# A change to a kernel

A Trainium2 kernel in raw Bass. Each change is traced through the code before it is run; then its result is given, and at the end why.

## The inputs

From the reference program:

~~~python
kernel_name = 'mk_gnn_resnorm_d1_gnn_r32_bc9e4c'
_drawn_inputs = setup_inputs
def setup_inputs(seed: int=0):
    np.random.seed(seed)
    _w = jnp.asarray
    def _rec_inputs():
        import jax
        import jax.numpy as jnp
        _gk = jax.random.key(seed)
        x = -2.02e-05 + 0.1 * jax.random.normal(jax.random.fold_in(_gk, 1), (50000, 64), jnp.float32)
        src = jax.random.randint(jax.random.fold_in(_gk, 2), (50000,), 0, 50000, jnp.int32)
        dst = jnp.minimum((50000 * jax.random.uniform(jax.random.fold_in(_gk, 3), (50000,)) ** 2.0).astype(jnp.int32), 49999)
        _o = jnp.argsort(dst, stable=True)
        src = src[_o]
        dst = dst[_o]
        edge_type_20 = jax.random.randint(jax.random.fold_in(_gk, 12), (50000,), 0, 20, jnp.int32)
        return (x, src, dst, edge_type_20)
    x, src, dst, edge_type_20 = _rec_inputs()
    def _L0_gnn_setup():
        import jax, jax.numpy as jnp
        import numpy as np
        N_ENT = 3125
        N_REL = 20
        N_EDGE = 31250
        C = 64
        N_HOPS = 2
        EPS = 1e-12
        def _agg(ent, rel, head, tail, etype, fc_w, fc_b):
            n = ent.shape[0]
            a_input = jnp.concatenate([ent[head], ent[tail]], axis=-1)
            e_input = jnp.sum((a_input @ fc_w.T + fc_b) * rel[etype], axis=-1)
            e = jax.nn.leaky_relu(e_input, negative_slope=0.2)
            m = jax.ops.segment_max(e, head, num_segments=n)
            exp_e = jnp.exp(e - m[head])
            denom = jax.ops.segment_sum(exp_e, head, num_segments=n)
            alpha = exp_e / denom[head]
            agg = jax.ops.segment_sum(ent[tail] * alpha[:, None], head, num_segments=n)
            return agg + ent
        key = jax.random.key(seed)
        k1, k2, k3, k4, k5 = jax.random.split(key, 5)
        entity_emb = jax.random.normal(k1, (N_ENT, C), dtype=jnp.float32) * 0.1
        relation_emb = jax.random.normal(k2, (N_REL, C), dtype=jnp.float32) * 0.1
        edge_index = jax.random.randint(k3, (2, N_EDGE), 0, N_ENT, dtype=jnp.int64)
        edge_type = jax.random.randint(k4, (N_EDGE,), 0, N_REL, dtype=jnp.int64)
        fc_w = jax.random.normal(k5, (C, 2 * C), dtype=jnp.float32) * (1.0 / np.sqrt(2 * C))
        fc_b = jnp.zeros((C,), dtype=jnp.float32)
        return {'entity_emb': entity_emb, 'relation_emb': relation_emb, 'edge_index': edge_index, 'edge_type': edge_type, 'fc_w': fc_w, 'fc_b': fc_b}
    _L0_gnn_all = _L0_gnn_setup()
    _L0_gnn_in = {k: v for k, v in _L0_gnn_all.items() if k in ('relation_emb', 'fc_w', 'fc_b')}
    del _L0_gnn_all
    return {'x': x, 'src': src, 'dst': dst, 'edge_type_20': edge_type_20, 'L0_gnn_relation_emb': _L0_gnn_in['relation_emb'], 'L0_gnn_fc_w': _L0_gnn_in['fc_w'], 'L0_gnn_fc_b': _L0_gnn_in['fc_b']}
def setup_inputs(seed=0):
    import zlib
    import numpy as np
    out = dict(_drawn_inputs(seed))
    spreads = {'L0_gnn_fc_b': (0.0, 0.8)}
    factors = {'L0_gnn_relation_emb': 3.756, 'L0_gnn_fc_w': 4.319}
    for name, (base, spread) in spreads.items():
        noise = np.random.default_rng([zlib.crc32(name.encode()), seed]).standard_normal(out[name].shape)
        drawn = base * np.exp(spread * noise) if base else spread * noise
        out[name] = jnp.asarray(drawn.astype(out[name].dtype))
    for name, factor in factors.items():
        out[name] = (out[name] * factor).astype(out[name].dtype)
    return out
~~~

## The kernel

This version passes the check below. Parts that the changes do not touch are left out, as marked.

~~~python
import struct
from contextlib import ExitStack
import concourse.bass as bass
from concourse import mybir
F32, F16, I32, U32 = mybir.dt.float32, mybir.dt.float16, mybir.dt.int32, mybir.dt.uint32
ALU = mybir.AluOpType
ACT = mybir.ActivationFunctionType
AX = mybir.AxisListType
P = 128
BIG = 1.0e30
FAR = 4.0e6
SB, SF = 16, 512
FB = 9
MID = 25088
LOWEST = 30 * 128
STEPS = tuple((m, bit) for m in range(1, SB + 1) for bit in range(m - 1, -1, -1))
class Link:
    def __init__(self, eng, sem):
        self.eng, self.sem, self.base = eng, sem, 0
        self.plain()
    def enter(self, i, per):
        self.i, self.per, self.n = i, per, 0
    def plain(self):
        self.i, self.per, self.n = 0, 0, 0
    def leave(self, steps):
        assert self.per == 0 or self.n == self.per, (self.n, self.per)
        self.base += steps * self.n
        self.plain()
    def __call__(self, ins, meanwhile=None):
        ins.then_inc(self.sem, 1)
        self.n += 1
        if meanwhile:
            meanwhile()
        self.eng.wait_ge(self.sem, self.base + self.n + self.i * self.per)
def build_gnn(nc, x, src, dst, etype, rel, fc_w, fc_b, out):
    N, C = x.shape
    E = src.shape[0]
    R = rel.shape[0]
    K = 14
    T = 2 * K * -(-max(N, E) // (P * 2 * K))
    NCH = T // K
    G = K // 2
    NPAD = P * T
    HI = NPAD // P
    CO = C + 1
    B0 = CO
    A0 = CO + R
    WT, WE = CO + R, CO + 2 * R
    full, rest = (E // T, E % T)
    PN, KN = 125, 16
    TN = N // PN
    NCN = TN // KN
    PS = 120
    assert E == N and HI <= 512 and full == P - 1 and PN * NCN * KN == N and NCN % 2 and NCN < NCH
    LO, HB, HH = 512, 4, NPAD // 512
    SP_ = NPAD // SF
# ... lines 57 to 59 left out
    def dram(name, shape, dt=F32):
        return nc.dram_tensor(name, shape, dt, kind="Internal").ap()
# ... lines 62 to 68 left out
    with ctx:
        def sb(name, shape, dt=F32):
            return ctx.enter_context(nc.sbuf_tensor(name, shape, dt))
        def pb(name, shape, dt=F32):
            return ctx.enter_context(nc.psum_tensor(name, shape, dt))
        def sem(name):
            return ctx.enter_context(nc.semaphore(name))
# ... lines 76 to 82 left out
        iota_r = sb("iota_r", [P, R])
# ... lines 84 to 86 left out
        before = sb("before", [P, P])
        lastp = sb("lastp", [P, P])
        step_p = sb("step_p", [P, P])
        after = sb("after", [P, P])
# ... lines 91 to 95 left out
        V = sb("V", [CO, 2 * R])
        eps = sb("eps", [P, 1])
        AE = sb("AE", [P, R, T])
# ... lines 99 to 138 left out
        first_end = sb("first_end", [P, T])
# ... lines 140 to 144 left out
        def carve(*dims):
            n = 1
            for d in dims:
                n *= d
            a = area[:, taken[0]:taken[0] + n]
            taken[0] += n
            names = "abcd"[:len(dims)]
            return a.rearrange(f"p ({' '.join(names)}) -> p {' '.join(names)}", **dict(zip(names[1:], dims[1:])))
# ... lines 153 to 158 left out
        rowO = carve(2, K, WE)
# ... lines 160 to 163 left out
        xr = carve(2, KN, WE)
        xc = carve(2, KN, C)
        nsq = carve(KN, C)
        KS = 16
# ... lines 168 to 178 left out
        typ = sb("typ", [P, K, R])
# ... lines 180 to 183 left out
        ex = sb("ex", [P, 2, K])
        decay = sb("decay", [P, CO, K + 1])
        XI = sb("XI", [P, CO, K + 1])
        SM = sb("SM", [P, CO + 1, K + 1])
        S, mb = SM[:, 0:CO, :], SM[:, CO, :]
        cap = sb("cap", [P, CO + 1, K])
        capm = sb("capm", [P, K])
        part = sb("part", [P, CO + 1])
        first = sb("first", [P, CO + 1])
        ss = sb("ss", [P, K])
        rs = sb("rs", [P, K])
        mean = sb("mean", [P, K])
        rd = sb("rd", [P, K])
# ... lines 197 to 209 left out
        KT = 4
        psR = [pb(f"psR{b}", [P, 512]) for b in range(2)]
# ... lines 212 to 218 left out
        held = flatT[:, 0:K * C].rearrange("p (k c) -> p k c", c=C)
        held_A = flatT[:, 0:K * R].rearrange("p (k r) -> p k r", r=R)
        held_typ = flatT[:, K * R:2 * K * R].rearrange("p (k r) -> p k r", r=R)
        held_part = flatT[:, 1024 - CO - 1:1024]
        small = flatT[:, 1024:1536]
        held_end, small = small[:, 0:T], small[:, T:]
        held_rd, held_rs, held_mean, held_iota, held_first, held_last = (
            small[:, a:a + n] for a, n in ((0, K), (K, K), (2 * K, K), (3 * K, R), (3 * K + R, R), (3 * K + 2 * R, R)))
        held_ex = psP[:, 1, 512 - 2 * K:512].rearrange("p (n k) -> p n k", n=2)
        held_decay = psP[:, :, :].rearrange("p n x -> p (n x)")[:, 0:CO * (K + 1)].rearrange("p (c k) -> p c k", k=K + 1)
        assert K * C <= 1024 - CO - 1 and 3 * K + 3 * R + T <= 512 and CO * (K + 1) <= 1024 - 2 * K
        s_src = sem("heads_loaded")
        s_load = sem("inputs_loaded")
        s_set = sem("more_constants_made")
        s_x = [sem(f"x_loaded{b}") for b in range(2)]
        s_clean = sem("pads_set")
        s_const = sem("constants_made")
        s_dve = sem("vector_chain")
# ... lines 237 to 257 left out
        s_digc = sem("tail_digits_copied")
# ... lines 259 to 272 left out
        s_cen = sem("node_rows_centred")
# ... lines 274 to 276 left out
        s_node = sem("node_rows_ready")
# ... lines 278 to 281 left out
        s_v = sem("rows_for_projection")
# ... lines 283 to 305 left out
        NPL = NN2
        assert NCN == 2 * NPL + 1 and NCH >= NCN + 3 and NPL + 2 == NP2
        def steps(eng, body, n, at=0):
            body(at, True)
            with eng.Fori(at + 1, n) as i:
                body(i, False)
        def cols(j, n=K):
            return bass.ds(j * n, n)
        node_halves = ((0, PS), (PS, PN))
        def turns(step):
            m, bit = STEPS[step]
            return m > FB and bit in (m - 1, FB - 1)
        KEYS_AT, KEYS_END = {}, 0
# ... lines 319 to 324 left out
        NODE_HALVES = [min(2 * NCN, 12 + n * 38 // 13) for n in range(14)]
        MORE = (T - 2 * NPL * KS) // 2
        assert 2 * MORE == T - 2 * NPL * KS and 0 <= MORE <= KS // 2
        def counted(j, static):
            return (j * (KS + MORE), KS + MORE) if static else (j * KS + 2 * MORE, KS)
        NST, NST2 = 2 * 16, 2 * 2 * 16
        @block.sync
        def _(sp):
            sp.wait_ge(s_clean, 1)
            for n, a in enumerate((src, dst, etype)):
                sp.dma_start(raw[0:full, n, :], a[0:full * T].rearrange("(p t) -> p t", t=T)).then_inc(s_load if n else s_src, 16)
                sp.dma_start(raw[full:P, n, 0:rest], a[full * T:E].rearrange("(p t) -> p t", p=1)).then_inc(s_load if n else s_src, 16)
            sp.dma_start(w_sb[:, :], fc_w).then_inc(s_load, 16)
            with nc.allow_non_contiguous_dma(reason="a small transposed weight"):
# ... lines 339 to 347 left out
            def x_in(j, b):
                for lo, hi in node_halves:
                    sp.dma_start(xs[lo:hi, b, :, :], xv[lo:hi, cols(j, KN), :]).then_inc(s_x[b], 16)
            def store(j, b):
                sp.wait_ge(s_nb, j + 1)
                for lo, hi in node_halves:
                    sp.dma_start(r0v[lo:hi, cols(j, KN), :], nR[lo:hi, b, :, :]).then_inc(s_nst[b], 16)
            x_in(0, 0)
            x_in(1, 1)
            def nodes(i, static):
                store(i * 2, 0)
                x_in(i * 2 + 2, 0)
                store(i * 2 + 1, 1)
                x_in(i * 2 + 3, 1)
# ... lines 362 to 377 left out
            def rows_in(j, b):
                for lo, hi in node_halves:
                    sp.dma_start(xr[lo:hi, b, :, :], r0v[lo:hi, cols(j, KN), :]).then_inc(s_x2[b], 16)
            def node_out(j, b):
                sp.wait_ge(s_node, j + 1)
                for to, of in ((r1v, xr), (ov, xc)):
                    for lo, hi in node_halves:
                        sp.dma_start(to[lo:hi, cols(j, KN), :], of[lo:hi, b, :, :]).then_inc(s_n2[b], 16)
            rows_in(0, 0)
            rows_in(1, 1)
            sp.wait_ge(s_digc, 1)
            sp.dma_start(tail_digits.rearrange("(c q) d p -> q c d p", c=4), digitsT[:, :, :, :]).then_inc(s_digs, 16)
            re = rows1[0:NPAD, :].rearrange("(p t) w -> p t w", t=T)
            xe = head_xs.rearrange("(p t) c -> p t c", t=T)
            def head_x(j, b):
                sp.wait_ge(s_xc, j + 1)
                sp.sem_inc(s_turn_sp, 1)
                sp.dma_start(xe[:, cols(j), :], rowX[:, b, :, :]).then_inc(s_xst[b], 16)
            def dump(j, b):
                sp.wait_ge(s_out, j + 1)
                sp.sem_inc(s_turn_sp, 1)
                sp.dma_start(re[:, cols(j), :], rowO[:, b, :, :]).then_inc(s_dump[b], 16)
            def first_hop(i, static):
                for b in range(2):
                    j = i * 2 + b
                    head_x(j, b)
                    if not (static and b == 0):
                        dump(j - 1, 1 - b)
                    node_out(j, b)
                    if b == 0 or not (isinstance(i, int) and i == NPL - 1):
                        sp.wait_ge(s_n2[b], NST2 * (i + 1))
                        rows_in(j + 2, b)
# ... lines 410 to 414 left out
            def digits_in(j, b):
                if not (isinstance(j, int) and j < 2):
                    sp.wait_ge(s_hot, j - 1)
                sp.dma_start(tail_d[:, b, :, :, :].rearrange("p k d q -> p (k d q)"),
                             tail_digits[cols(j), :, :].rearrange("k d q -> (k d q)").partition_broadcast(P)
                             ).then_inc(s_digl[b], 16)
# ... lines 421 to 435 left out
            def heads(i, static):
                for b in range(2):
                    j = i * 2 + b
                    sp.wait_ge(s_idx, NCH + j + 1)
                    sp.dma_start(rowH[:, b, :, :], re[:, cols(j), :]).then_inc(s_hl[b], 16)
                    sp.dma_start(rowX[:, b, :, :], xe[:, cols(j), :]).then_inc(s_hl[b], 16)
                    if not (isinstance(i, int) and i >= NPL):
                        digits_in(j + 4, b)
# ... lines 444 to 492 left out
            def gather(j, b, n, tab, to):
                for k in range(K):
                    pool.indirect_dma_start(
                        out=to[:, b, k, 0:tab.shape[1]], out_offset=None, in_=tab,
                        in_offset=bass.IndirectOffsetOnAxis(ap=gi[:, b, n, k:k + 1].bitcast(U32), axis=0),
                    ).then_inc(s_gat[b], 16)
# ... lines 499 to 503 left out
            def both(i, static):
                for b in range(2):
                    pool.wait_ge(s_idx, i * 2 + b + 1)
                    pool.sem_inc(s_turn, 1)
                    gather(i * 2 + b, b, 0, rows0, rowH)
                    gather(i * 2 + b, b, 1, rows0, rowT)
# ... lines 510 to 526 left out
            def tails(j, b):
                pool.wait_ge(s_idx, NCH + j + 1)
                pool.sem_inc(s_turn, 1)
                gather(j, b, 1, rows1, rowT)
            def write(j, b):
                pool.wait_ge(s_row, j + 1)
                pool.sem_inc(s_turn, 1)
                for k in range(K):
                    pool.indirect_dma_start(
                        out=out, out_offset=bass.IndirectOffsetOnAxis(ap=place[:, b, k:k + 1].bitcast(U32), axis=0),
                        in_=rowO[:, b, k, 0:C], in_offset=None, bounds_check=N - 1, oob_is_err=False,
                    ).then_inc(s_wr[b], 16)
            tails(0, 0)
            tails(1, 1)
            def pair(i, static):
                for b in range(2):
                    tails(i * 2 + b + 2, b)
                    write(i * 2 + b, b)
# ... lines 545 to 555 left out
        def _(pe):
            te = nc.tensor
            pe.wait_ge(s_const, 18)
            def weights():
                pe.wait_ge(s_load, 16 * 10)
                pe.wait_ge(s_set, 9)
                te.matmul(psM[0:C, 0:R], w_sb[:, C:2 * C], relT[:, :], start=True, stop=True).then_inc(s_bc, 1)
                te.matmul(psM[0:C, R:2 * R], w_sb[:, 0:C], relT[:, :], start=True, stop=True).then_inc(s_bc, 1)
                te.matmul(psM[:, 2 * R:3 * R], bias_rep[:, :], relT[:, :], start=True, stop=True).then_inc(s_bc, 1)
            def transposes(row, n, parts, w, tr):
                for t in range(0, n, KT):
                    for k in range(t, min(t + KT, n)):
                        te.transpose(psT[0:w, t // KT, (k - t) * P:(k - t) * P + parts], row(k),
                                            ident[0:parts, 0:parts])
                    pe.drain().then_inc(tr, 1)
            def products(n, parts, w, pr):
                half = -(-n // 2)
                for k in range(n):
                    te.matmul(psP[0:parts, k // half, (k % half) * w:(k % half + 1) * w],
                                     vT[:, k * P:k * P + parts], V[:, 0:w], start=True, stop=True)
                pe.drain().then_inc(pr, 1)
            def node_transposes(j):
                pe.wait_ge(s_x[j % 2], 32 * (j // 2 + 1))
                if j > 0:
                    pe.wait_ge(s_ntc, j)
                for t in range(0, KN, KT):
                    for k in range(t, t + KT):
                        last = te.transpose(psT[0:C, t // KT, (k - t) * P:(k - t) * P + PN], xs[0:PN, j % 2, k, :],
                                            ident[0:PN, 0:PN])
                    last.then_inc(s_ntr, 1)
            def node_products(j):
                pe.wait_ge(s_ntc, j + 1)
                if j > 0:
                    pe.wait_ge(s_nb, j)
                products(KN, PN, 2 * R, s_npr)
            def node_half(n):
                if n % 2 == 0:
                    node_transposes(n // 2)
                else:
                    node_products(n // 2)
            def turn_edges(step, turned):
                pe.wait_ge(s_key, turned)
                for c in range(SF // P):
                    last = te.transpose(psK[:, c * P:(c + 1) * P], keys[KEYS_AT[step]][:, c * P:(c + 1) * P], ident[:, :])
                last.then_inc(s_keyT, 1)
                pe.wait_ge(s_kind, turned)
                for c in range(SF // P):
                    last = te.matmul(psY[:, c * P:(c + 1) * P], kinds[:, c * P:(c + 1) * P], ident_h[:, :],
                                     start=True, stop=True)
                last.then_inc(s_kindT, 1)
# ... lines 606 to 623 left out
            def project(j, b):
                pe.wait_ge(s_v, j + 1)
                pe.sem_inc(s_turn_pe, 1)
                transposes(lambda k: rowO[:, b, k, 0:CO], K, P, CO, s_tr)
                pe.wait_ge(s_trc, j + 1)
                if not (isinstance(j, int) and j == 0):
                    pe.wait_ge(s_out, j)
                products(K, P, 2 * R, s_pr)
            def count(j, static, half):
                t0, n = counted(j, static)
                s0 = t0 if static else 2 * MORE
                for k in range(KS // 2) if half == 0 else range(KS // 2, n):
                    pe.wait_ge(s_sgn, t0 + k + 1)
                    te.matmul(psC, sign_lo[:, (s0 + k) % KS, :], sign_hi[:, (s0 + k) % KS, :],
                              start=static and t0 + k == 0, stop=True, skip_group_check=True)
                    pe.drain().then_inc(s_cnt, 1)
# ... lines 640 to 660 left out
            def first_hop(i, static):
                for b in range(2):
                    count(i * 2 + b, static, 0)
                    project(i * 2 + b, b)
                    count(i * 2 + b, static, 1)
# ... lines 666 to 669 left out
            pe.wait_ge(s_map, 2)
            te.matmul(psR[1][:, 0:HI], step_p[:, :], totals[:, :], start=True, stop=True).then_inc(s_mapd, 1)
            project(NCN - 1, 0)
            pe.wait_ge(s_map, 3)
# ... lines 674 to 676 left out
            for h in range(2):
                pe.wait_ge(s_mat, 4 + 3 * h + 1)
                te.matmul(psM[:, 0:P], ones[:, :], dg[:, 0, :], start=True, stop=True).then_inc(s_bc, 1)
                pe.wait_ge(s_mat, 4 + 3 * h + 2)
                te.transpose(psM[:, P:2 * P], sx[:, :], ident[:, :]).then_inc(s_bc, 1)
                pe.wait_ge(s_mat, 4 + 3 * h + 3)
                te.matmul(psR[0][:, 0:CO], sxT[:, :], S[:, :, K], start=True, stop=True).then_inc(s_bc, 1)
                if h == 0:
                    pe.wait_ge(s_v, NCH + 1)
                    pe.sem_inc(s_turn_pe, 1)
                    transposes(lambda k: rowO[:, 0, k, 0:CO], 1, P, CO, s_tr)
                    pe.wait_ge(s_trc, NCH + 1)
                    pe.wait_ge(s_out, NCH)
                    products(1, P, 2 * R, s_pr)
                    def ahead(i, static):
                        for b in range(2):
                            look(i * 2 + b + 3, psM)
# ... lines 694 to 696 left out
        def _(act):
            sc_ = nc.scalar
            act.wait_ge(s_const, 18)
            def copies(tr, done, out_sem, n, w, parts, link_sem, rows):
                nb = -(-n // KT)
                for t in range(nb):
                    k0, k1 = t * KT, min((t + 1) * KT, n)
                    act.wait_ge(tr, done + t + 1)
                    o = w[0:rows, k0 * P:k1 * P].rearrange("p (k q) -> p k q", q=P)[:, :, 0:parts]
                    i = psT[0:rows, t, 0:(k1 - k0) * P].rearrange("p (k q) -> p k q", q=P)[:, :, 0:parts]
                    sc_.copy(o, i).then_inc(out_sem if t == nb - 1 else link_sem, 1)
            NB, NBN = -(-K // KT), -(-KN // KT)
            def node(j):
# ... lines 710 to 712 left out
                for t in range(NBN):
                    act.wait_ge(s_ntr, j * NBN + t + 1)
                    o = vT[0:C, t * KT * P:(t + 1) * KT * P].rearrange("p (k q) -> p k q", q=P)[:, :, 0:PN]
                    sc_.copy(o, psT[0:C, t, :].rearrange("p (k q) -> p k q", q=P)[:, :, 0:PN]).then_inc(
                        s_ntc if t == NBN - 1 else s_act, 1)
                act.wait_ge(s_x[b], 32 * (i + 1))
                if j >= 2:
                    act.wait_ge(s_nst[b], NST * i)
                sc_.copy(nR[0:PN, b, :, 0:C], xs[0:PN, b, :, :]).then_inc(s_act, 1)
                act.wait_ge(s_npr, j + 1)
                pr = psP[0:PN, :, 0:KN // 2 * 2 * R].rearrange("p n (k r) -> p n k r", r=2 * R)
                sc_.copy(nR[0:PN, b, :, B0:WE].rearrange("p (n k) r -> p n k r", n=2), pr).then_inc(s_nb, 1)
            def node_square(j, b):
                act.wait_ge(s_cen, j + 1)
                sc_.activation(nsq[0:PN, :, :], xc[0:PN, b, :, :], ACT.Square).then_inc(s_nsq, 1)
            def node_root(j):
                act.wait_ge(s_nroot, 2 * j + 1)
                sc_.activation(ns[0:PN, 2, :], ns[0:PN, 0, :], ACT.Sqrt).then_inc(s_nrt, 1)
            def node_deviation(j):
                act.wait_ge(s_nroot, 2 * j + 2)
                sc_.activation(ns[0:PN, 3, :], ns[0:PN, 1, :], ACT.Sqrt, bias=eps[0:PN, :], scale=1.0 / C).then_inc(s_nrt, 1)
            def signs(j, static, part):
                t0, n = counted(j, static)
                s0 = t0 if static else 2 * MORE
                for k in (range(KS // 2), range(KS // 2, n - KS // 4), range(n - KS // 4, n))[part]:
                    if not (static and t0 + k < KS):
                        act.wait_ge(s_cnt, t0 + k - KS + 1)
                    sc_.activation(sign_lo[:, (s0 + k) % KS, :], iota_h[:, 0:P], ACT.Sign, bias=half_lo[:, bass.ds(t0 + k, 1)])
                    sc_.activation(sign_hi[:, (s0 + k) % KS, :], iota_h[:, :], ACT.Sign,
                                   bias=half_hi[:, bass.ds(t0 + k, 1)]).then_inc(s_sgn, 1)
            def projected(j, b):
                act.wait_ge(s_pr, j + 1)
                if not (isinstance(j, int) and j < 2):
                    act.wait_ge(s_kept, j)
                sc_.copy(rowO[:, b, :, B0:WE].rearrange("p (n k) r -> p n k r", n=2),
                         psP[:, :, 0:K // 2 * 2 * R].rearrange("p n (k r) -> p n k r", r=2 * R)).then_inc(s_out, 1)
            for n in range(NCN):
                node(n)
            for h in range(2):
# ... lines 752 to 754 left out
                if h == 0:
                    act.wait_ge(s_half, 1)
                def chunk(j, b, static, i, nodes=h == 0, columns=h == 0, h=h, nr=nr, r0=r0, e0=e0):
                    act.wait_ge(s_dl, e0 + j + 1)
                    ex_, decay_ = (ex[:, :, :], decay) if h == 0 else (held_ex, held_decay)
                    sc_.activation(ex_, dl[:, :, :], ACT.Exp).then_inc(s_exp, 1)
                    act.wait_ge(s_exp, h * NCH + j + 1)
                    sc_.copy(decay_[:, :, 1:K + 1], ex_[:, 0:1, :].to_broadcast([P, CO, K])).then_inc(s_ex, 1)
                    if h == 0:
                        if not static:
                            act.wait_ge(s_xst[b], 16 * i)
                        sc_.copy(rowX[:, b, :, :], rowH[:, b, :, 0:C]).then_inc(s_xc, 1)
                    if nodes:
                        node_square(j, b)
                    if columns:
                        signs(j, static, 0)
                    for n in range(nr):
                        act.wait_ge(s_sq, r0 + j * nr + n + 1)
                        sc_.activation(sq[:, :, :], v[:, :, :], ACT.Square).then_inc(s_sqd, 1)
                        if nodes:
                            node_root(j)
                        act.wait_ge(s_ask, r0 + j * nr + n + 1)
                        sc_.activation(rs[:, :], ss[:, :], ACT.Sqrt).then_inc(s_rt, 1)
                    if columns:
                        signs(j, static, 1)
                    if nodes:
                        node_deviation(j)
                    if columns:
                        signs(j, static, 2)
                    if h == 0:
                        if not (static and b == 0):
                            projected(j - 1, 1 - b)
                        copies(s_tr, j * NB, s_trc, K, vT, P, s_act, CO)
                def pair(i, static, chunk=chunk):
                    chunk(i * 2, 0, static, i)
                    chunk(i * 2 + 1, 1, static, i)
# ... lines 791 to 794 left out
                if h == 0:
                    projected(NCH - 1, 1)
                act.wait_ge(s_dl, e0 + NCH + 1)
                sc_.activation(sx[:, :], mm[:, :], ACT.Exp, bias=sv[:, 2:3]).then_inc(s_mat, 1)
                sc_.activation(sv[:, 4:5], sv[:, 3:4], ACT.Exp).then_inc(s_ex, 1)
                if h == 0:
                    act.wait_ge(s_dump[0], 16 * NP2)
                for n in range(nr):
                    act.wait_ge(s_sq, r0 + NCH * nr + n + 1)
                    sc_.activation(sq[:, 0:1, :], v[:, 0:1, :], ACT.Square).then_inc(s_sqd, 1)
                    act.wait_ge(s_ask, r0 + NCH * nr + n + 1)
                    sc_.activation(rs[:, 0:1], ss[:, 0:1], ACT.Sqrt).then_inc(s_rt, 1)
                if h == 0:
                    copies(s_tr, NCH * NB, s_trc, 1, vT, P, s_act, CO)
                    act.wait_ge(s_pr, NCH + 1)
                    sc_.copy(rowO[:, 0, 0, B0:WE], psP[:, 0, 0:2 * R]).then_inc(s_out, 1)
        @block.vector
        def _(dve):
            ve = nc.vector
            link = Link(dve, s_dve)
            def wide(a, n=K, c=C, p=P):
                return a.unsqueeze(2).to_broadcast([p, n, c])
            dve.wait_ge(s_const, 18)
# ... lines 818 to 840 left out
            def take_weights():
                dve.wait_ge(s_set, 9)
                dve.wait_ge(s_bc, 3)
                link(ve.tensor_copy(V[0:C, 0:2 * R], psM[0:C, 0:2 * R]))
                ve.tensor_copy(V[C:CO, R:2 * R], psM[C:CO, 2 * R:3 * R]).then_inc(s_mat, 1)
            ss_, w, nrm, dev, ssv, r, m, m2, s, t = (ns[0:PN, n, :] for n in range(10))
            def node_centre(j, b, i):
                X = xr[0:PN, b, :, 0:C]
                dve.wait_ge(s_x2[b], 32 * (i + 1))
                link(ve.tensor_reduce(m, X, AX.X, ALU.add))
                ve.scalar_tensor_tensor(xc[0:PN, b, :, :], wide(m, KN, C, PN), 1.0 / C, X, ALU.mult, ALU.subtract).then_inc(s_cen, 1)
                link(ve.tensor_tensor(m2, m, m, ALU.mult))
            def node_squares(j):
                dve.wait_ge(s_nsq, j + 1)
                link(ve.tensor_reduce(ssv, nsq[0:PN, :, :], AX.X, ALU.add))
                ve.scalar_tensor_tensor(ss_, m2, 1.0 / C, ssv, ALU.mult, ALU.add).then_inc(s_nroot, 1)
            def node_scales(j):
                dve.wait_ge(s_nrt, 2 * j + 1)
                link(ve.tensor_scalar(r, nrm, 1e-12, None, ALU.max))
                link(ve.reciprocal(r, r))
                link(ve.tensor_tensor(t, nrm, r, ALU.mult))
                link(ve.tensor_scalar(t, t, 1e-12, None, ALU.max))
                link(ve.reciprocal(t, t))
                link(ve.tensor_tensor(s, r, t, ALU.mult))
                link(ve.tensor_scalar(s, s, 1.0, None, ALU.add))
                link(ve.tensor_tensor(t, s, s, ALU.mult))
                ve.tensor_tensor(w, t, ssv, ALU.mult).then_inc(s_nroot, 1)
            def node_rows(j, b):
                link(ve.tensor_tensor(xr[0:PN, b, :, 0:WT], xr[0:PN, b, :, 0:WT], wide(r, KN, WT, PN), ALU.mult))
                ve.memset(xr[0:PN, b, :, C:CO], 1.0)
                dve.wait_ge(s_nrt, 2 * j + 2)
                link(ve.reciprocal(dev, dev))
                link(ve.scalar_tensor_tensor(t, s, -1.0, dev, ALU.mult, ALU.mult))
                ve.tensor_tensor(xc[0:PN, b, :, :], xc[0:PN, b, :, :], wide(t, KN, C, PN), ALU.mult).then_inc(s_node, 1)
            def sides(a, step):
                m_, bit = STEPS[step]
                x_ = 1 << (bit if bit < FB else bit - FB)
                halves = a.rearrange("p (n s x) -> p n s x", s=2, x=x_)
                if m_ <= FB and bit == m_ - 1:
                    return halves[:, :, 0, :], halves[:, :, 1, ::-1]
                return halves[:, :, 0, :], halves[:, :, 1, :]
            def half(a, step):
                bit = STEPS[step][1]
                return a.rearrange("p (n x) -> p n x", x=1 << (bit if bit < FB else bit - FB))
            made = [0]
            def did(ins):
                ins.then_inc(s_step, 1)
                made[0] += 1
                return made[0]
            at = {"keys": 0, "key_made": 0, "kind_made": 0, "left": None, "turned": 0, "read": 0}
            def kinds_1():
                if at["left"]:
                    step, _ = at["left"]
                    ya, yb = sides(kinds[:, :], step)
                    dve.wait_ge(s_step, at["kind_made"])
                    at["delta"] = did(ve.tensor_tensor(half(delta[:, :], step), yb, ya, ALU.subtract))
            def kinds_2():
                if at["left"]:
                    step, swap_made = at["left"]
                    dve.wait_ge(s_step, max(at["delta"], swap_made))
                    at["moved"] = did(ve.tensor_tensor(delta[:, :], delta[:, :], swap[:, step % 2, :], ALU.mult))
            def kinds_3():
                if at["left"]:
                    step, _ = at["left"]
                    ya, yb = sides(kinds[:, :], step)
                    of = half(delta[:, :], step)
                    dve.wait_ge(s_step, at["moved"])
                    did(ve.tensor_tensor(ya, ya, of, ALU.add))
                    last = ve.tensor_tensor(yb, yb, of, ALU.subtract)
                    at["left"] = None
                    return last
# ... lines 912 to 969 left out
            def indices(j, b, h):
                if h == 0:
                    link(ve.tensor_copy(gi[:, b, 0, :], head_i[:, cols(j)]))
                    ve.tensor_copy(gi[:, b, 1, :], tail_i[:, cols(j)]).then_inc(s_idx, 1)
                else:
                    ve.tensor_scalar(gi[:, b, 1, :], tail_row[:, cols(j)], 4.0, None, ALU.mult).then_inc(s_idx, 1)
            def row_table():
# ... lines 977 to 982 left out
                link(ve.tensor_copy(totals[:, 0:1], spread[:, 0:1]))
                ve.tensor_tensor(totals[:, 1:HI], spread[:, 1:HI], spread[:, 0:HI - 1], ALU.subtract).then_inc(s_map, 1)
                dve.wait_ge(s_map, 2)
                link(ve.tensor_scalar(row_of[:, :], totals[:, :], 0.25, -1.0, ALU.mult, ALU.add))
# ... lines 987 to 1000 left out
            def hots(j, b, i):
                dve.wait_ge(s_digl[b], 16 * (i + 1))
                if not (isinstance(j, int) and j == 0):
                    dve.wait_ge(s_took, j * 4)
                lows = tail_d[:, b, :, 0, :]
                for c in range(HB):
                    ve.tensor_scalar(hot_lo[:, c, :].rearrange("p (k q) -> p k q", q=P), lows, lo_id[:, c:c + 1], None, ALU.is_equal)
                ve.tensor_scalar(hot_hi[0:HH, :].rearrange("p (k q) -> p k q", q=P), tail_d[0:HH, b, :, 1, :], lo_id[0:HH, 0:1], None,
                                 ALU.is_equal).then_inc(s_hot, 1)
            def choose(j, gs):
                for g in gs:
                    of = slice(4 * g * P, min(4 * g + 4, K) * P)
                    dve.wait_ge(s_look, j * 4 + g + 1)
                    ve.tensor_tensor(chosen[0:HH, of], hot_hi[0:HH, of], psR[g % 2][0:HH, 0:of.stop - of.start],
                                     ALU.mult).then_inc(s_took, 1)
            def take_rows(j, sums):
                dve.wait_ge(s_sum, j + 1)
                ve.tensor_scalar(tail_row[:, cols(j)], sums, 1.0, None, ALU.mult).then_inc(s_rank, 1)
# ... lines 1019 to 1066 left out
            ve.tensor_copy(digitsT[:, :, 0, :], psR[0][0:T // 4, :].rearrange("q (c p) -> q c p", p=P))
            ve.tensor_copy(digitsT[:, :, 1, :], psR[1][0:T // 4, :].rearrange("q (c p) -> q c p", p=P)).then_inc(s_digc, 1)
            def finish_norm(K0, root, root_to):
                dve.wait_ge(s_sqd, root)
                ve.tensor_reduce(ss[:, 0:K0], sq[:, 0:K0, :], AX.X, ALU.add).then_inc(s_ask, 1)
                dve.wait_ge(s_rt, root)
                link(ve.tensor_scalar(rs[:, 0:K0], rs[:, 0:K0], 1e-12, None, ALU.max))
                link(ve.reciprocal(root_to[:, 0:K0], rs[:, 0:K0]))
            def finish(h, K0, b, rowsH, rowsX, root, pr, agg, meanwhile, free, stored=True, i=0):
                vv = v[:, 0:K0, :]
                via, rd_, rs_, mean_ = (vv, rd, rs, mean) if h == 0 else (held[:, 0:K0, :], held_rd, held_rs, held_mean)
                link(ve.tensor_tensor(via, agg, wide(rd_[:, 0:K0], K0), ALU.mult))
                ve.tensor_tensor(vv, via, rowsH[:, :, 0:C], ALU.add).then_inc(s_sq, 1)
                if h == 0:
                    free()
                meanwhile[0]()
                finish_norm(K0, root + 1, rs_)
                if h == 0:
                    if not stored:
                        dve.wait_ge(s_dump[b], 16 * i)
                    ve.tensor_tensor(rowO[:, b, 0:K0, 0:C], vv, wide(rs[:, 0:K0], K0), ALU.mult).then_inc(s_v, 1)
                    meanwhile[1]()
                    if K0 == 1:
                        dve.wait_ge(s_out, pr)
                else:
                    link(ve.tensor_tensor(via, vv, wide(rs_[:, 0:K0], K0), ALU.mult))
                    link(ve.tensor_tensor(vv, via, rowsX, ALU.add))
                    free()
                    link(ve.tensor_reduce(mean_[:, 0:K0], vv, AX.X, ALU.add))
                    link(ve.tensor_scalar(mean_[:, 0:K0], mean_[:, 0:K0], 1.0 / C, None, ALU.mult))
                    ve.tensor_tensor(vv, vv, wide(mean_[:, 0:K0], K0), ALU.subtract).then_inc(s_sq, 1)
                    meanwhile[1]()
                    dve.wait_ge(s_sqd, root + 2)
                    link(ve.tensor_reduce(ss[:, 0:K0], sq[:, 0:K0, :], AX.X, ALU.add))
                    ve.tensor_scalar(ss[:, 0:K0], ss[:, 0:K0], 1.0 / C, 1e-5, ALU.mult, ALU.add).then_inc(s_ask, 1)
                    dve.wait_ge(s_rt, root + 2)
                    link(ve.reciprocal(rs_[:, 0:K0], rs[:, 0:K0]))
                    link(ve.tensor_tensor(rowO[:, b, 0:K0, 0:C], vv, wide(rs_[:, 0:K0], K0), ALU.mult))
            def nothing():
                pass
            def keep_A(j, b):
                dve.wait_ge(s_out, j + 1)
                ve.tensor_tensor(AE[:, :, cols(j)], rowO[:, b, :, A0:A0 + R].rearrange("p k r -> p r k"),
                                 mid_end[:, cols(j)].unsqueeze(1).to_broadcast([P, R, K]), ALU.mult).then_inc(s_kept, 1)
            def spread_A(r0_, r1_):
                for r_ in range(r0_, r1_):
                    ve.tensor_tensor_scan(AE[:, r_, ::-1], not_end[:, ::-1], AE[:, r_, ::-1], 0.0,
                                          ALU.mult, ALU.add).then_inc(s_spread, 1)
            dve.sem_inc(s_kept, 1)
            PER = (34, 30)
            for h in range(2):
                nr, r0, e0, x0 = 1 + h, (0, NCH + 1)[h], h * (NCH + 1), h * (NCH + 1)
                link(ve.memset(mb, -BIG))
                link(ve.memset(S[:, :, :], 0.0))
                link(ve.memset(first[:, :], 0.0))
                def chunk(j, b, static, ahead, i, nodes=h == 0, look=None, taking=None, h=h, nr=nr, r0=r0, e0=e0, x0=x0):
                    cc = cols(j)
                    H, Tl = rowH[:, b, :, :], rowT[:, b, :, :]
                    if taking and h == 0:
                        take_rows(taking[0], psX)
                    if look:
                        hots(*look)
                    typ_, iota_ = (typ, iota_r) if h == 0 else (held_typ, held_iota)
                    ex_, decay_, rd_, part_ = (ex, decay, rd, part) if h == 0 else (held_ex, held_decay, held_rd, held_part)
                    link(ve.tensor_tensor(typ_[:, :, :], iota_[:, :].unsqueeze(1).to_broadcast([P, K, R]),
                                          wide(type_f[:, cc], K, R), ALU.is_equal))
                    if h == 0:
                        dve.wait_ge(s_gat[b], 16 * 2 * K * (i + 1))
                        link(ve.tensor_tensor(sc[:, :, :], H[:, :, A0:A0 + R], Tl[:, :, B0:B0 + R], ALU.add))
                    else:
# ... lines 1137 to 1148 left out
                    link(ve.tensor_copy(mb[:, 0:1], mb[:, K:K + 1]))
                    link(ve.tensor_tensor_scan(mb[:, 1:K + 1], cut[:, cc], e2[:, :], mb[:, 0:1], ALU.add, ALU.max))
                    link(ve.tensor_tensor(dl[:, 0, :], mb[:, 0:K], mb[:, 1:K + 1], ALU.subtract))
                    link(ve.tensor_tensor(dl[:, 0, :], dl[:, 0, :], cut[:, cc], ALU.add))
                    ve.tensor_tensor(dl[:, 1, :], e2[:, :], mb[:, 1:K + 1], ALU.subtract).then_inc(s_dl, 1)
                    if nodes:
                        node_centre(j, b, i)
                    link(ve.tensor_copy(XI[:, :, 0], S[:, :, K]))
                    dve.wait_ge(s_ex, x0 + j + 1)
                    link(ve.tensor_tensor(XI[:, :, 1:K + 1], Tl[:, :, 0:CO].rearrange("p k c -> p c k"),
                                          ex_[:, 1:2, :].to_broadcast([P, CO, K]), ALU.mult))
                    link(ve.tensor_tensor_scan(S[:, :, :].rearrange("p c k -> p (c k)"), decay_[:, :, :].rearrange("p c k -> p (c k)"),
                                               XI[:, :, :].rearrange("p c k -> p (c k)"), 0.0, ALU.mult, ALU.add))
                    link(ve.reciprocal(rd_[:, :], S[:, C, 1:K + 1]))
                    if h == 1 and not (static and i == 0):
                        dve.wait_ge(s_wr[b], 16 * K * i)
                    def capture():
                        if h == 0 and not static:
                            keep_A(j - 2, b)
                        fe = (first_end if h == 0 else held_end)[:, cc]
                        link(ve.tensor_tensor(cap[:, :, :], SM[:, :, 1:K + 1], fe.unsqueeze(1).to_broadcast([P, CO + 1, K]), ALU.mult))
                        link(ve.tensor_reduce(part_[:, :], cap[:, :, :], AX.X, ALU.add))
                        link(ve.tensor_tensor(first[:, :], first[:, :], part_[:, :], ALU.add))
                        if nodes:
                            node_squares(j)
                        if taking and h == 1:
                            take_rows(taking[0], psM[:, 0:K])
                        if look:
                            choose(look[0], range(2))
                    def rest():
                        if nodes:
                            node_scales(j)
                            node_rows(j, b)
                        if look:
                            choose(look[0], range(2, 3 if h == 1 else 4))
                    def free():
                        if ahead:
                            if h == 0:
                                dve.wait_ge(s_xc, j + 1)
                            indices(j + 2, b, h)
                    finish(h, K, b, H, rowX[:, b, :, :], r0 + j * nr, j + 1, S[:, 0:C, 1:K + 1].rearrange("p c k -> p k c"), (capture, rest), free,
                           static and i == 0, i)
                    if h == 1:
                        ve.tensor_copy(place[:, b, :], write_f[:, cc]).then_inc(s_row, 1)
                        if look:
                            choose(look[0], range(3, 4))
                def pair(i, static, h=h, chunk=chunk):
                    link.enter(i, 2 * PER[h])
                    for b in range(2):
                        q = i * 2 + b + 3
                        chunk(i * 2 + b, b, static, True, i, look=(q, 1 - b, i + 1 + b) if h == 1 else None,
                              taking=(q - 1,) if h == 1 and not (static and b == 0) else None)
                link.base += link.n
                steps(dve, pair, NPL)
                link.leave(NPL)
                for j in range(2 * NPL, NCH):
                    if h == 0 and j == NCN - 1:
                        row_table()
# ... lines 1207 to 1227 left out
                if h == 0:
                    spread_A(2, 3)
                dve.wait_ge(s_ex, x0 + NCH + 1)
                link(ve.tensor_scalar(first[:, 0:CO], first[:, 0:CO], sv[:, 4:5], None, ALU.mult))
                dve.wait_ge(s_bc, 6 + 3 * h + 3)
# ... lines 1233 to 1242 left out
                if h == 1:
                    ve.tensor_copy(capm[:, 0:1], rs[:, 0:1]).then_inc(s_si, 1)
                    break
                dve.wait_ge(s_out, NCH + 1)
                ve.tensor_copy(held_first, rowO[:, 0, 0, A0:A0 + R]).then_inc(s_si, 1)
                indices(0, 0, 1)
                indices(1, 1, 1)
# ... lines 1250 to 1257 left out
_INS = ['x', 'src', 'dst', 'edge_type_20', 'L0_gnn_relation_emb', 'L0_gnn_fc_w', 'L0_gnn_fc_b']
def kernel(**inputs):
# ... lines 1260 to 1265 left out
    for name in _INS:
        a = _np.ascontiguousarray(inputs[name])
        arrays[f"in_{name}"] = a
        args.append(nc.dram_tensor(f"in_{name}", a.shape, _mybir.dt.from_np(a.dtype), kind="ExternalInput").ap())
    out = nc.dram_tensor("out_0", inputs['x'].shape, _mybir.dt.float32, kind="ExternalOutput").ap()
# ... lines 1271 to 1274 left out
~~~

## The check

Each version is built for the chip and then run in the instruction-level simulator with its race detector on. The run must end, and the outputs must be finite and agree with the reference within bounds. A version can fail by a data race, a semaphore race, a deadlock, NaN or inf, wrong values, a read of memory that it has not written, or a refusal by the build. The simulator fills memory that was never written with NaN and refuses most reads of bytes that still belong to an earlier tile.

## Change 1, to the kernel above

~~~diff
--- before.py
+++ after.py
@@ -224,6 +224,10 @@
         held_end, small = small[:, 0:T], small[:, T:]
         held_rd, held_rs, held_mean, held_iota, held_first, held_last = (
             small[:, a:a + n] for a, n in ((0, K), (K, K), (2 * K, K), (3 * K, R), (3 * K + R, R), (3 * K + 2 * R, R)))
+        kept_end, keep = psR[1][:, 0:T], psR[1][:, T:]
+        kept_rd, kept_rs, kept_iota = keep[:, 0:K], keep[:, K:2 * K], keep[:, 2 * K:2 * K + R]
+        kept_m, kept_r, kept_t = (keep[0:PN, 2 * K + R + n * KN:2 * K + R + (n + 1) * KN] for n in range(3))
+        assert T + 2 * K + R + 3 * KN <= 512
         held_ex = psP[:, 1, 512 - 2 * K:512].rearrange("p (n k) -> p n k", n=2)
         held_decay = psP[:, :, :].rearrange("p n x -> p (n x)")[:, 0:CO * (K + 1)].rearrange("p (c k) -> p c k", k=K + 1)
         assert K * C <= 1024 - CO - 1 and 3 * K + 3 * R + T <= 512 and CO * (K + 1) <= 1024 - 2 * K
@@ -844,11 +848,14 @@
                 link(ve.tensor_copy(V[0:C, 0:2 * R], psM[0:C, 0:2 * R]))
                 ve.tensor_copy(V[C:CO, R:2 * R], psM[C:CO, 2 * R:3 * R]).then_inc(s_mat, 1)
             ss_, w, nrm, dev, ssv, r, m, m2, s, t = (ns[0:PN, n, :] for n in range(10))
-            def node_centre(j, b, i):
+            def node_centre(j, b, i, kept):
                 X = xr[0:PN, b, :, 0:C]
                 dve.wait_ge(s_x2[b], 32 * (i + 1))
                 link(ve.tensor_reduce(m, X, AX.X, ALU.add))
-                ve.scalar_tensor_tensor(xc[0:PN, b, :, :], wide(m, KN, C, PN), 1.0 / C, X, ALU.mult, ALU.subtract).then_inc(s_cen, 1)
+                if kept:
+                    link(ve.tensor_scalar(kept_m, m, 1.0, None, ALU.mult))
+                ve.scalar_tensor_tensor(xc[0:PN, b, :, :], wide(kept_m if kept else m, KN, C, PN), 1.0 / C, X,
+                                        ALU.mult, ALU.subtract).then_inc(s_cen, 1)
                 link(ve.tensor_tensor(m2, m, m, ALU.mult))
             def node_squares(j):
                 dve.wait_ge(s_nsq, j + 1)
@@ -865,13 +872,16 @@
                 link(ve.tensor_scalar(s, s, 1.0, None, ALU.add))
                 link(ve.tensor_tensor(t, s, s, ALU.mult))
                 ve.tensor_tensor(w, t, ssv, ALU.mult).then_inc(s_nroot, 1)
-            def node_rows(j, b):
-                link(ve.tensor_tensor(xr[0:PN, b, :, 0:WT], xr[0:PN, b, :, 0:WT], wide(r, KN, WT, PN), ALU.mult))
+            def node_rows(j, b, kept):
+                if kept:
+                    link(ve.tensor_scalar(kept_r, r, 1.0, None, ALU.mult))
+                link(ve.tensor_tensor(xr[0:PN, b, :, 0:WT], xr[0:PN, b, :, 0:WT], wide(kept_r if kept else r, KN, WT, PN), ALU.mult))
                 ve.memset(xr[0:PN, b, :, C:CO], 1.0)
                 dve.wait_ge(s_nrt, 2 * j + 2)
                 link(ve.reciprocal(dev, dev))
-                link(ve.scalar_tensor_tensor(t, s, -1.0, dev, ALU.mult, ALU.mult))
-                ve.tensor_tensor(xc[0:PN, b, :, :], xc[0:PN, b, :, :], wide(t, KN, C, PN), ALU.mult).then_inc(s_node, 1)
+                t_ = kept_t if kept else t
+                link(ve.scalar_tensor_tensor(t_, s, -1.0, dev, ALU.mult, ALU.mult))
+                ve.tensor_tensor(xc[0:PN, b, :, :], xc[0:PN, b, :, :], wide(t_, KN, C, PN), ALU.mult).then_inc(s_node, 1)
             def sides(a, step):
                 m_, bit = STEPS[step]
                 x_ = 1 << (bit if bit < FB else bit - FB)
@@ -1072,9 +1082,9 @@
                 dve.wait_ge(s_rt, root)
                 link(ve.tensor_scalar(rs[:, 0:K0], rs[:, 0:K0], 1e-12, None, ALU.max))
                 link(ve.reciprocal(root_to[:, 0:K0], rs[:, 0:K0]))
-            def finish(h, K0, b, rowsH, rowsX, root, pr, agg, meanwhile, free, stored=True, i=0):
+            def finish(h, K0, b, rowsH, rowsX, root, pr, agg, meanwhile, free, stored=True, i=0, kept=False):
                 vv = v[:, 0:K0, :]
-                via, rd_, rs_, mean_ = (vv, rd, rs, mean) if h == 0 else (held[:, 0:K0, :], held_rd, held_rs, held_mean)
+                via, rd_, rs_, mean_ = (vv, kept_rd if kept else rd, kept_rs if kept else rs, mean) if h == 0 else (held[:, 0:K0, :], held_rd, held_rs, held_mean)
                 link(ve.tensor_tensor(via, agg, wide(rd_[:, 0:K0], K0), ALU.mult))
                 ve.tensor_tensor(vv, via, rowsH[:, :, 0:C], ALU.add).then_inc(s_sq, 1)
                 if h == 0:
@@ -1084,7 +1094,7 @@
                 if h == 0:
                     if not stored:
                         dve.wait_ge(s_dump[b], 16 * i)
-                    ve.tensor_tensor(rowO[:, b, 0:K0, 0:C], vv, wide(rs[:, 0:K0], K0), ALU.mult).then_inc(s_v, 1)
+                    ve.tensor_tensor(rowO[:, b, 0:K0, 0:C], vv, wide(rs_[:, 0:K0], K0), ALU.mult).then_inc(s_v, 1)
                     meanwhile[1]()
                     if K0 == 1:
                         dve.wait_ge(s_out, pr)
@@ -1113,21 +1123,23 @@
                     ve.tensor_tensor_scan(AE[:, r_, ::-1], not_end[:, ::-1], AE[:, r_, ::-1], 0.0,
                                           ALU.mult, ALU.add).then_inc(s_spread, 1)
             dve.sem_inc(s_kept, 1)
-            PER = (34, 30)
+            link(ve.tensor_copy(kept_end, first_end[:, :]))
+            link(ve.tensor_copy(kept_iota, iota_r[:, :]))
+            PER = (36, 30)
             for h in range(2):
                 nr, r0, e0, x0 = 1 + h, (0, NCH + 1)[h], h * (NCH + 1), h * (NCH + 1)
                 link(ve.memset(mb, -BIG))
                 link(ve.memset(S[:, :, :], 0.0))
                 link(ve.memset(first[:, :], 0.0))
-                def chunk(j, b, static, ahead, i, nodes=h == 0, look=None, taking=None, h=h, nr=nr, r0=r0, e0=e0, x0=x0):
+                def chunk(j, b, static, ahead, i, nodes=h == 0, look=None, taking=None, kept=False, h=h, nr=nr, r0=r0, e0=e0, x0=x0):
                     cc = cols(j)
                     H, Tl = rowH[:, b, :, :], rowT[:, b, :, :]
                     if taking and h == 0:
                         take_rows(taking[0], psX)
                     if look:
                         hots(*look)
-                    typ_, iota_ = (typ, iota_r) if h == 0 else (held_typ, held_iota)
-                    ex_, decay_, rd_, part_ = (ex, decay, rd, part) if h == 0 else (held_ex, held_decay, held_rd, held_part)
+                    typ_, iota_ = (typ, kept_iota if kept else iota_r) if h == 0 else (held_typ, held_iota)
+                    ex_, decay_, rd_, part_ = (ex, decay, kept_rd if kept else rd, part) if h == 0 else (held_ex, held_decay, held_rd, held_part)
                     link(ve.tensor_tensor(typ_[:, :, :], iota_[:, :].unsqueeze(1).to_broadcast([P, K, R]),
                                           wide(type_f[:, cc], K, R), ALU.is_equal))
                     if h == 0:
@@ -1152,7 +1164,7 @@
                     link(ve.tensor_tensor(dl[:, 0, :], dl[:, 0, :], cut[:, cc], ALU.add))
                     ve.tensor_tensor(dl[:, 1, :], e2[:, :], mb[:, 1:K + 1], ALU.subtract).then_inc(s_dl, 1)
                     if nodes:
-                        node_centre(j, b, i)
+                        node_centre(j, b, i, kept)
                     link(ve.tensor_copy(XI[:, :, 0], S[:, :, K]))
                     dve.wait_ge(s_ex, x0 + j + 1)
                     link(ve.tensor_tensor(XI[:, :, 1:K + 1], Tl[:, :, 0:CO].rearrange("p k c -> p c k"),
@@ -1165,7 +1177,7 @@
                     def capture():
                         if h == 0 and not static:
                             keep_A(j - 2, b)
-                        fe = (first_end if h == 0 else held_end)[:, cc]
+                        fe = ((kept_end if kept else first_end) if h == 0 else held_end)[:, cc]
                         link(ve.tensor_tensor(cap[:, :, :], SM[:, :, 1:K + 1], fe.unsqueeze(1).to_broadcast([P, CO + 1, K]), ALU.mult))
                         link(ve.tensor_reduce(part_[:, :], cap[:, :, :], AX.X, ALU.add))
                         link(ve.tensor_tensor(first[:, :], first[:, :], part_[:, :], ALU.add))
@@ -1178,7 +1190,7 @@
                     def rest():
                         if nodes:
                             node_scales(j)
-                            node_rows(j, b)
+                            node_rows(j, b, kept)
                         if look:
                             choose(look[0], range(2, 3 if h == 1 else 4))
                     def free():
@@ -1187,7 +1199,7 @@
                                 dve.wait_ge(s_xc, j + 1)
                             indices(j + 2, b, h)
                     finish(h, K, b, H, rowX[:, b, :, :], r0 + j * nr, j + 1, S[:, 0:C, 1:K + 1].rearrange("p c k -> p k c"), (capture, rest), free,
-                           static and i == 0, i)
+                           static and i == 0, i, kept)
                     if h == 1:
                         ve.tensor_copy(place[:, b, :], write_f[:, cc]).then_inc(s_row, 1)
                         if look:
@@ -1197,7 +1209,8 @@
                     for b in range(2):
                         q = i * 2 + b + 3
                         chunk(i * 2 + b, b, static, True, i, look=(q, 1 - b, i + 1 + b) if h == 1 else None,
-                              taking=(q - 1,) if h == 1 and not (static and b == 0) else None)
+                              taking=(q - 1,) if h == 1 and not (static and b == 0) else None,
+                              kept=h == 0)
                 link.base += link.n
                 steps(dve, pair, NPL)
                 link.leave(NPL)
~~~

### Trace

**Step 1. Hunks in order.**
1. Names in `psR[1]`: `kept_end` (T columns), `kept_rd`, `kept_rs` (K each), `kept_iota` (R), `kept_m/kept_r/kept_t` (KN each, partitions 0:PN), plus an assert.
2. `node_centre` gains `kept`: an extra linked copy m → `kept_m`, then the centring operand.
3. `node_rows` gains `kept`: a linked copy r → `kept_r`, and `kept_t` as destination and operand.
4. `finish` picks `kept_rd`/`kept_rs`; the `rowO` product uses `rs_`.
5. Two linked copies before the hop loop; `PER` becomes (36, 30).
6. `chunk` picks `kept_iota`, `kept_rd`, `kept_end` and passes `kept` on.
7. `pair` passes `kept=h == 0`.

**Step 2. Sizes.** E = N = 50000 and K = 14, so T = 28·ceil(50000/3584) = 28·14 = 392. Then NCH = 28, TN = 400, NCN = 25, NPL = 12. Offsets in `psR[1]`: end 0:392, rd 392:406, rs 406:420, iota 420:440, m 440:456, r 456:472, t 472:488. The assert sums to 392+28+20+48 = 488 ≤ 512. No two names overlap, and all sit in one 2 KiB bank.

**Step 3. Does the link count still match?** `leave` asserts `self.n == self.per`. The old count was 34 per hop-0 chunk. A kept chunk adds `link(...kept_m...)` and `link(...kept_r...)`, while the `kept_t` write replaces an existing link. That gives 36, and 2·36 = 72 = `2 * PER[0]`. Static and loop trips link equally: `keep_A` has no link. The first trip waits on base+1 up to base+72, trip i = 6 starts at base+432+1, and trip 11 ends at base+864. `leave(12)` adds 864. Hop 1 adds no link and keeps 30.

**Step 4. Are the two plain copies counted?** They run with per = 0 and raise n by 2. `link.base += link.n` before `steps` folds them in, and `enter` then clears n. The three memsets are folded the same way. The semaphore sequence stays exact.

**Step 5. Do any instructions now take two PSUM tensor inputs?** By the Trainium skill's PSUM page the second such input would read as zeros.
- typ: `kept_iota` with `type_f`, whose declaration is left out; the hop-1 branch already pairs it with PSUM `held_iota`.
- cap: `SM` (sb) with `kept_end`.
- via: `S` with `kept_rd`, written into `v`.
- `rowO` product: `vv` with `kept_rs`.
- centring: `wide(kept_m)` with `xr`; row scaling: `xr` with `kept_r`; final: `xc` with `kept_t`.
- `kept_t` is written from s and dev, both in `ns`.

In hop 0, `via` is `vv`, not the PSUM `held`. One PSUM input each. All outputs to PSUM are fp32, so the 4-byte write rule holds. The engine is Vector, never GpSimd.

**Step 6. Is every kept byte written before it is read?**
- `kept_end`: written whole before the loop, linked.
- `kept_iota`: the same, from `iota_r`, a constant behind the `s_set` wait.
- `kept_rd`: `link(ve.reciprocal(rd_[:, :], S[:, C, 1:K + 1]))` in `chunk`, and `finish` picks the same name through `kept`.
- `kept_rs`: `finish_norm(K0, root + 1, rs_)` ends in `link(ve.reciprocal(root_to...))`. The clamp stays on `rs`, where ScalarE writes its root. The product now reads `rs_`; reading `rs` would have been unreciprocated, so that edit is needed and present.
- `kept_m`, `kept_r`, `kept_t`: each linked directly before its reader.

With `kept` false, chunks 24 to 27 and the K0 = 1 tail give `rs_ = rs`, as before.

**Step 7. Is `first_end` complete when copied?** Its writer is in lines left out. Its old reader in the printed lines was the first `capture`, many links later. The copy now comes right after the definitions, and a Vector writer with no wait before it would be a read-after-write fault. The visible instructions just ahead are the `digitsT` copies after the sort work, neither writing `first_end`. No printed line shows an unfinished writer; the exact order cannot be seen.

**Step 8. The old tenant of `psR[1]`.** `ve.tensor_copy(digitsT[:, :, 1, :], psR[1][0:T // 4, :]...)` reads the bank, and the next Vector datapath instruction is `link(ve.tensor_copy(kept_end, ...))`, which writes it. No wait stands between. Is this write-after-read a race? Both run on VectorE. The VectorE page says the next op does not start until the pipe has emptied, and its warning concerns a read after a write. Here the earlier op only reads the bank, so the later write cannot overtake those reads. PE's own writes of these digits must have ended before the digit copy read them. ScalarE does not touch the bank in any printed line.

**Step 9. Who else uses the bank in chunks 0 to 23?** PE's `first_hop` does `count` (psC) and `project` (psT, psP). Where do psC, psM and psX lie? Their declarations are left out. psT needs 4 banks for `t // KT` 0..3, psP 2 and psR 2, which fills all 8. psC is 392 columns wide and accumulates throughout the pair loop of hop 0, so it probably shares a psR bank. If that were `psR[1]`, PE writes would collide with the kept reads. The printed `te.matmul(psR[1][:, 0:HI], step_p, totals)` follows a table made from the counts, which fits psC in `psR[0]`, but it does not prove that. In `chunk`, `take_rows(..., psX)` and the looks in hop 0 are reached only with `look`/`taking`, which `pair` leaves None for h = 0.

**Step 10. When does PE take `psR[1]` back?** `pe.wait_ge(s_map, 2)` precedes the matmul, and `s_map` is raised in `row_table()`, called at j = NCN-1 = 24, after the pair loop. The last kept read is the `kept_t` product of chunk 23, in the FIFO ahead of several links before `s_map`. The linked waits inside `row_table` drain it, so the matmul is ordered after it. Its `start=True` write lands on columns 0:392 and overwrites `kept_end`, and no kept name is used after that.

**Step 11. Reuse across chunks.** `kept_t` is read by the `s_node` product without a link; its next write is a whole chunk of links later. `kept_rs` is read before `s_v` and next rewritten a chunk later as well. `kept_m` is read before `s_cen`, and the linked m2 op follows. `kept_r` is read by a linked product. Each closes through later links on the in-order queue.

**Step 12. Operand form.** `fe` uses `cols(j)` with a register offset on a PSUM view, as `held_end` does; the element step is 4 bytes, hence aligned. All starts are at partition 0, and 0:125 is a plain dim-0 range. The `unsqueeze(2).to_broadcast` applies to two-dimensional views only.

**Step 13. Weighing.** No printed line yields a fault: counts, PSUM input rule, first writes and hand-back to PE all close. The riskiest new access is the kept traffic in `psR[1]` beside the running count; its end is closed by `pe.wait_ge(s_map, 2)`, while psC's bank remains unseen. The second doubt is the earlier read of `first_end`. A race would be the likeliest failure if either went wrong. The forecast is a pass.

Verdict before the run: it passes the check (chance of passing: 80 in 100).

### Result

The version failed with a data race.

~~~text
RaceCondition: Single-core race (core 0)
WRITE(psR1) without proper synchronization with prior op READ(psR1) which is DVE instruction #1072, but this WRITE is only synchronized with DVE instructions through #1069.
Prior Instruction I-6658 : DVE TensorCopy out=[dt.float16@digitsT_set+128:[[1024, 98], [256, 4], [1, 128]]] in=[dt.float32@psR1_set:[[512, 98], [1, 512]]]  update:S[tail_digits_copied]++1
Current Instruction I-6660 : DVE TensorCopy out=[dt.float32@psR1_set:[[512, 128], [1, 392]]] in=[dt.float32@first_end_set:[[392, 128], [1, 392]]]  update:S[vector_chain]++1
~~~

## Trying a fix

The message sets the READ of `psR1` by DVE instruction #1072 (I-6658), the second `digitsT` copy, against the WRITE by I-6660, whose 392 columns identify `link(ve.tensor_copy(kept_end, first_end[:, :]))`. Nothing printed between them waits for #1072: it raises `s_digc`, on which in the printed lines only SyncE waits, while the new copy is synchronized only through #1069. Queue order starts the copy later but does not prove that the read has ended, so step 8 cleared it wrongly. That new line set the race off. VectorE must wait for the read's completion before its first write to the bank. `s_digc >= 1` says exactly that; a link on the digit copy would not fit, since its completion already signals SyncE. One wait also covers `kept_iota` and every later kept write.

~~~diff
--- before.py
+++ after.py
@@ -1124,4 +1124,5 @@
                                           ALU.mult, ALU.add).then_inc(s_spread, 1)
             dve.sem_inc(s_kept, 1)
+            dve.wait_ge(s_digc, 1)
             link(ve.tensor_copy(kept_end, first_end[:, :]))
             link(ve.tensor_copy(kept_iota, iota_r[:, :]))
~~~

The read of `psR1` raises `s_digc` on completion, so the added wait orders it before all kept writes. The wait needs only an instruction already queued on VectorE, so it cannot deadlock, and it changes neither `n` nor `PER`. What remains is a fault hidden behind this one: `psC` could share the bank of `psR[1]`, or a left-out line could use it during hop 0. Later kept rewrites and the hand-back through `s_map` look closed, so a pass is likely. Chance of passing: 85 in 100.

The patched version passed the check.

The pass confirms that waiting for the digit read before the first kept write clears the race. It was not run on a chip. The wait cures the fault: it orders the missing pair and keeps the whole change. That "only SyncE waits" on `s_digc` holds for the printed lines; left-out lines cannot be checked.

## Why change 1 failed

The rule comes from the message: on VectorE, a write over bytes that an earlier VectorE instruction reads needs a completion wait or an explicit drain, and queue order does not count. Before the change, the printed Vector code after the digit copies went on to SBUF memsets, so no write there needed that order.

Chip harm is open. The Trainium skill's VectorE page has the next op start after the pipe empties, yet says that an op which is not held starts earlier; the staleness it measures is that of a read after a write. Write-after-read on a chip: not run.

The trace in hindsight. Step 8 found the exact pair, wrote "No wait stands between", and closed it with "the later write cannot overtake those reads". That took the pipe flush as an ordering which the race detector accepts, and passed over the same page's remark that an op which is not held starts earlier.

The printed code showed the gap. The digit copy ends in `.then_inc(s_digc, 1)` and not in `link`, and between it and the new copy the printed lines have only `dve.sem_inc(s_kept, 1)`. The kernel otherwise spends a `link` on nearly every dependence inside this engine.

Step 9's bank layout, with `psC` "probably" in a `psR` bank, was a guess. Step 13 ranked the kept traffic beside the running count and the early read of `first_end` as the risks, while the first write into the bank was the fault; its "No printed line yields a fault" is false, because the lines quoted in step 8 do. The patched version passes with both accesses in place, though the added wait now also stands before the early read of `first_end`. The counts of 36 and 72 in step 3 hold.

To carry over. When a change makes an engine write over bytes that the same engine has just read, in PSUM or in SBUF, find before the first new write an explicit drain or a wait on the completion of that last read, or of a later compute instruction (not a `sem_inc`) on the same in-order Vector queue; a `link` on the new write waits only after it and does not supply one.
